# A change to a kernel

A Trainium2 kernel in raw Bass. Each change is traced through the code before it is run; then its result is given, and at the end why.

## The inputs

From the reference program:

~~~python
kernel_name = 'mk_recurrent_d2_jaxref_r8_5fe01c'
~~~

The reference program's inputs, by name, type and shape:

~~~text
L0_attn_x: float32 [32, 256, 128]
L0_attn_time_decay: float32 [128, 1]
L0_attn_time_first: float32 [128, 1]
L0_attn_time_mix: float32 [1, 1, 128]
L0_attn_Wk: float32 [128, 128]
L0_attn_Wv: float32 [128, 128]
L0_attn_Wr: float32 [128, 128]
L0_attn_Wo: float32 [128, 128]
L0_ffn_k0: bool [256, 512]
L0_ffn_k1: bool [512, 512]
L0_ffn_k2: bool [512, 128]
L0_ffn_s0: float32 []
L0_ffn_s1: float32 []
L0_ffn_s2: float32 []
L1_attn_W_in: float32 [128, 512]
L1_attn_conv_w: float32 [256, 1, 4]
L1_attn_conv_b: float32 [256]
L1_attn_W_x: float32 [256, 288]
L1_attn_W_dt: float32 [16, 256]
L1_attn_b_dt: float32 [256]
L1_attn_W_out: float32 [256, 128]
L1_ffn_shared_up: float32 [2, 64, 128]
L1_ffn_shared_down: float32 [2, 128, 64]
L1_ffn_routed_up: float32 [16, 64, 128]
L1_ffn_routed_down: float32 [16, 128, 64]
L1_ffn_router_w: float32 [16, 128]
~~~

## The kernel

This version passes the check below. Parts that the changes do not touch are left out, as marked.

~~~python
from contextlib import ExitStack
import math
import concourse.bass as bass
from concourse import mybir
ALU = mybir.AluOpType
ACT = mybir.ActivationFunctionType
AX = mybir.AxisListType
F32 = mybir.dt.float32
F16 = mybir.dt.float16
BF16 = mybir.dt.bfloat16
U8 = mybir.dt.uint8
P = 128
# ... lines 13 to 17 left out
XS = 2.0 ** 11
W0S = 2.0 ** -4
# ... lines 20 to 27 stand in the diff
b_stat b_vareps b_rstd b_centred b_xn b_xnT b_xh b_xl b_xin b_res b_rout b_u0 b_conv b_thu b_xc2 b_xch b_xcl b_thr b_r2
b_mx b_lg b_pe b_sum b_rs b_top b_fill b_rep b_gt b_gn b_g1 b_g2 b_g3 b_g4 b_gtT b_gT
b_up b_act b_high0 b_low0 b_actg b_high b_low b_gate b_down b_d b_xdt b_e b_em b_ln b_delta b_c b_cr b_b b_bx b_scan b_y b_s b_thf b_gp b_sg b_sgT b_out
stored
""".split()
def build(nc, A, out):
    B, T, C = A["L0_attn_x"].shape
    SEQ = 512 // T
    N = SEQ * T
    J = N // P
    G = B * T // N
    F = A["L0_ffn_k0"].shape[1]
    FC = F // P
    DI = A["L1_attn_W_in"].shape[1] // 2
    IC = DI // P
    DS = A["L1_attn_W_dt"].shape[0]
    TAPS = A["L1_attn_conv_w"].shape[2]
    NR, E, _ = A["L1_ffn_routed_up"].shape
    NS = A["L1_ffn_shared_up"].shape[0]
    TOP_K = 4
    UC = (NS + NR) * E // P
# ... lines 49 to 51 left out
    I_IN, I_UP, I_RW, I_WX, I_DT, I_DN, I_CW, I_CB = range(8)
    NSC = 8
    X_SC, X_IN, X_TANH, C_FAC, B_FAC, D_FAC, A_SC, F_FAC = range(8)
    x_d = A["L0_attn_x"].rearrange("b t c -> (b t) c").rearrange("(g p j) c -> g p (j c)", p=P, j=J)
    out_d = out.rearrange("b t c -> (b t) c").rearrange("(g p j) c -> g p (j c)", p=P, j=J)
    with ExitStack() as ctx:
        def sb(name, shape, dt=F32):
            return ctx.enter_context(nc.sbuf_tensor(name, shape, dt))
        sem = {n: ctx.enter_context(nc.semaphore(n)) for n in SEM_NAMES}
        bank = [ctx.enter_context(nc.psum_tensor(f"bank{i}", [P, 512], F32)) for i in range(8)]
# ... lines 62 to 64 left out
        ones = sb("ones", [P, P])
# ... lines 66 to 68 left out
        wsq = sb("wsq", [P, 4, P])
        k0_u = sb("k0_u", [P, 2, F], U8)
        k1_u = sb("k1_u", [P, FC, F], U8)
        k2_u = sb("k2_u", [P, FC, P], U8)
        scal = sb("scal", [P, 3])
        chan = sb("chan", [P, 3])
        w_in = sb("w_in", [P, 2 * DI])
        cw = sb("cw", [P, IC, TAPS])
        cb = sb("cb", [P, IC])
        bdt = sb("bdt", [P, IC])
        wx = sb("wx", [P, IC, 2 * DS + DI])
# ... lines 80 to 85 left out
        w0 = sb("w0", [P, F], F16)
        w0d = sb("w0d", [P, F])
        w1 = sb("w1", [P, FC, F], F16)
        w2 = sb("w2", [P, FC, P], F16)
        sg_ = sb("sg_", [P, 2])
        sab = sb("sab", [P, 2])
        w0c = sb("w0c", [P, 1])
        w1c = sb("w1c", [P, 2])
        c3 = sb("c3", [P, 4])
        tch = sb("tch", [P, 4])
        dec = sb("dec", [P, T])
# ... lines 97 to 102 left out
        amax = sb("amax", [P, NSC])
        pow2 = sb("pow2", [P, NSC])
        wsc = sb("wsc", [P, NSC])
        inv = sb("inv", [P, NSC])
        xinv = sb("xinv", [P, 3])
        bnd = sb("bnd", [P, 2])
        fac = sb("fac", [P, 8])
        cbs = sb("cbs", [P, IC])
        cwi = sb("cwi", [P, IC])
# ... lines 112 to 119 left out
        wbs = sb("wbs", [P, IC])
# ... lines 121 to 128 left out
        xh = sb("xh", [P, N], F16)
        xl = sb("xl", [P, N], F16)
# ... lines 131 to 133 left out
        prev = sb("prev", [P, SEQ, T])
# ... lines 135 to 140 left out
        def tile(layer, shape, dt=F32):
            size = math.prod(shape[1:]) * (2 if dt in (F16, BF16) else 4) // 4
            flat = arena[0:shape[0], used[layer]:used[layer] + size]
            used[layer] += size
            flat = flat if dt == F32 else flat.bitcast(dt)
# ... lines 146 to 190 left out
        delta = tile(1, [P, IC, N])
        cr = tile(1, [P, IC, N])
# ... lines 193 to 207 stand in the diff
        loads_b = [
            (w_in[:, :], A["L1_attn_W_in"]),
            (cw[:, :, :], A["L1_attn_conv_w"].rearrange("(k p) a t -> p k (a t)", p=P)),
            (cb[:, :], A["L1_attn_conv_b"].rearrange("(k p) -> p k", p=P)),
            (bdt[:, :], A["L1_attn_b_dt"].rearrange("(k p) -> p k", p=P)),
            (wx[:, :, :], A["L1_attn_W_x"].rearrange("(k p) m -> p k m", p=P)),
            (wdt[:, :], A["L1_attn_W_dt"]),
            (w_out[:, :, :], A["L1_attn_W_out"].rearrange("(k p) m -> p k m", p=P)),
            (up_n[:, 0, :], A["L1_ffn_shared_up"].rearrange("s e h -> (s e) h")),
            (up_n[:, 1:UC, :], A["L1_ffn_routed_up"].rearrange("(k r) e h -> (r e) k h", r=P // E)),
            (dn_n[:, 0, :].rearrange("h (s e) -> h s e", e=E), A["L1_ffn_shared_down"].rearrange("s h e -> h s e")),
            (dn_n[:, 1:UC, :].rearrange("h k (r e) -> h (k r) e", e=E),
# ... lines 220 to 226 stand in the diff
        dn_b[-1] += [(wx[:, k, 0:DS], P) for k in range(IC)]
        batches = up_b + dn_b
        UB, NB = len(up_b), len(up_b) + len(dn_b)
        assert len(up_b[-1]) == 2 and len(dn_b[-1]) == 1 + IC
        b_T, b_K, b_V, b_RX, b_Z0, b_Z1, b_S, b_F = bank
        q_T, q_Q, _, _, _, _, q_S, q_F = bank
# ... lines 233 to 236 left out
        def after(eng, semaphore, value):
            if not (isinstance(value, int) and value <= 0):
                eng.wait_ge(semaphore, value)
        def has(n):
# ... lines 241 to 256 stand in the diff
            return ap.rearrange("p (s t) -> p s t", s=SEQ)
# ... lines 258 to 263 stand in the diff
                sp.wait_ge(sem["x_loaded"], n * 16)
                sp.dma_start(xs_of(n), x_d[bass.ds(n, 1)].rearrange("g p f -> (g p) f")).then_inc(sem["x_loaded"], 16)
            with sp.Fori(0, G) as n:
                sp.wait_ge(sem["b_out"], n + 1)
                sp.dma_start(out_d[bass.ds(n, 1)].rearrange("g p f -> (g p) f"), xs_of(n)).then_inc(sem["stored"], 16)
            sp.wait_ge(sem["stored"], 16 * G)
# ... lines 270 to 275 stand in the diff
                            pattern=[[-1, P]], channel_multiplier=1).then_inc(sem["ident_ready"], 1)
            g.memset(epsc[:, :], EPS).then_inc(sem["const_ready"], 1)
            g.memset(neghalf[:, :], -0.5).then_inc(sem["const_ready"], 1)
            pool.wait_ge(sem["const_ready"], 3)
            def normalise_step(n, ph, step):
                if step == 0:
                    pool.wait_ge(sem[ph + "stat"], n + 1)
                    g.tensor_tensor(ve[:, :], mv[:, :, 1], epsc[:, :], ALU.add).then_inc(sem[ph + "vareps"], 1)
                    pool.wait_ge(sem[ph + "vareps"], n + 1)
                    g.tensor_tensor(rstd[:, :], ve[:, :], neghalf[:, :], ALU.pow).then_inc(sem[ph + "rstd"], 1)
                elif step == 1:
                    after(pool, sem[ph + "xnT"], n)
                    g.tensor_tensor(xn[:, :, :], xs_of(n).rearrange("p (j c) -> p j c", j=J),
                                    mv[:, :, 0:1].to_broadcast([P, J, P]), ALU.subtract).then_inc(sem[ph + "centred"], 1)
# ... lines 290 to 294 left out
            def normalise(n, ph):
                for step in range(3):
                    normalise_step(n, ph, step)
            normalise(0, "a_")
            g.memset(ones[:, :], 1.0).then_inc(sem["const_ready"], 1)
            g.memset(prev[:, :, 0:1], 0.0).then_inc(sem["const_ready"], 1)
            g.memset(Pk[:, :, 0:1], 0.0).then_inc(sem["const_ready"], 1)
            g.memset(Pv[:, :, 0:1], 0.0).then_inc(sem["const_ready"], 1)
# ... lines 303 to 308 stand in the diff
                    pool.wait_ge(sem["a_rec"], m + 1)
                    pool.wait_ge(sem["a_ysr"], m + 1)
# ... lines 311 to 314 left out
                if has(f):
                    pool.wait_ge(sem["a_wkc"], f + 1)
                    pool.wait_ge(sem["a_scanK"], f + 1)
                    g.tensor_tensor(seqs(wk[:, :]), seqs(wkc[:, :]), Pk[:, :, 0:T], ALU.add).then_inc(sem["a_wk"], 1)
                    pool.wait_ge(sem["a_kvc"], f + 1)
                    pool.wait_ge(sem["a_scanV"], f + 1)
                    g.tensor_tensor(seqs(wkv[:, :]), seqs(kvc[:, :]), Pv[:, :, 0:T], ALU.add).then_inc(sem["a_wkv"], 1)
# ... lines 322 to 328 stand in the diff
                    v = sel[:, :, :].rearrange("k c (h e) -> k c h e", e=E)
                    g.affine_select(out=v, in_=v, compare_op=ALU.not_equal, fill=1.0, base=-NR * b,
# ... lines 331 to 339 stand in the diff
                g.tensor_tensor(pl[:, r, :], prod[:, r, :], ph[:, r, :], ALU.subtract).then_inc(sem["b_low"], 1)
            def layer1(n):
# ... lines 342 to 353 left out
                        g.tensor_tensor(yb[:, k, :], H[:, k, :], cr[:, k, :], ALU.mult).then_inc(sem["b_y"], 1)
                if has(f):
# ... lines 356 to 362 stand in the diff
            a = nc.scalar
            for dst, src in loads_a:
                actv.dma_start(dst, src).then_inc(sem["wa_loaded"], 16)
            actv.wait_ge(sem["wa_loaded"], WA_ALL)
            a.activation(sg_[:, :], scal[:, 0:2], ACT.Sign).then_inc(sem["signs_ready"], 1)
            a.activation(tch[:, 0:1], chan[:, 0:1], ACT.Exp).then_inc(sem["chan_ready"], 1)
# ... lines 369 to 376 stand in the diff
                    after(actv, sem["a_f"], n)
                a.activation(hh[:, layer, j, :], b_Z[j % 2][:, :], ACT.Relu).then_inc(sem[("a_hi0", "a_hi1")[layer]], 1)
            def layer0(n):
                f, m = n, n - 1
                if has(f):
                    actv.wait_ge(sem["a_xnT"], f + 1)
                    after(actv, sem["a_xm"], f)
                    a.activation(prev[:, :, 1:T], seqs(b_T[:, :])[:, :, 0:T - 1], ACT.Copy,
                                 scale=tch[:, 3:4]).then_inc(sem["a_prev"], 1)
                    after(actv, sem["a_z0"], FC * f)
                    a.activation(xh[:, :], b_T[:, :], ACT.Copy, scale=XS).then_inc(sem["a_xh"], 1)
# ... lines 388 to 390 left out
                if has(f):
                    actv.wait_ge(sem["a_k"], f + 1)
                    after(actv, sem["a_ekm"], f)
                    a.activation(ek[:, :], b_K[:, :], ACT.Exp).then_inc(sem["a_ek"], 1)
                if has(m):
                    high(1, m, 2)
                if has(f):
                    actv.wait_ge(sem["a_ekm"], f + 1)
                    after(actv, sem["a_wk"], f)
                    a.activation(wkc[:, :], ekm[:, :], ACT.Copy, scale=tch[:, 2:3], bias=WK_EPS).then_inc(sem["a_wkc"], 1)
                if has(m):
                    high(1, m, 3)
                if has(f):
                    actv.wait_ge(sem["a_kv"], f + 1)
                    after(actv, sem["a_wkv"], f)
                    a.activation(kvc[:, :], kv[:, :], ACT.Copy, scale=tch[:, 2:3]).then_inc(sem["a_kvc"], 1)
# ... lines 407 to 412 left out
                    high(0, f, 1)
# ... lines 414 to 425 stand in the diff
                    w = min(UC * P - 4 * b * P, 4 * P)
                    last = a.activation(to[:, 4 * b * P:4 * b * P + w], (b_K, b_V)[i % 2][:, 0:w], ACT.Copy,
                                        scale=wsc[:, sc:sc + 1])
# ... lines 429 to 440 stand in the diff
                def step_size(k):
                    actv.wait_ge(sem["b_d"], IC * m + k + 1)
                    after(actv, sem["b_delta"], IC * m)
                    a.activation(xdt[:, k, :], (q_T, q_S)[k][:, :], ACT.Identity, scale=fac[:, D_FAC:D_FAC + 1],
# ... lines 445 to 451 left out
                def conv_input(k):
                    actv.wait_ge(sem["b_xin"], IC * f + k + 1)
                    after(actv, sem["b_conv"], IC * f * (TAPS - 1))
                    after(actv, sem["b_xc2"], IC * f)
                    a.activation(xi[:, k, :, TAPS - 1:], seqs(q_U[k][:, :]), ACT.Copy, scale=fac[:, X_IN:X_IN + 1])
                    a.activation(u[:, k, :], q_U[k][:, :], ACT.Identity, scale=cwi[:, k:k + 1],
                                 bias=cbs[:, k:k + 1]).then_inc(sem["b_u0"], 1)
# ... lines 459 to 475 left out
                    actv.wait_ge(sem["b_up"], UC * f + c + 1)
# ... lines 477 to 508 left out
                if has(f):
                    actv.wait_ge(sem["b_lg"], f + 1)
                    after(actv, sem["b_gt"], f)
                    a.activation(pe_[:, :, 0:NR], lg[:, :, :], ACT.Exp, scale=xinv[:, I_RW:I_RW + 1]).then_inc(sem["b_pe"], 1)
# ... lines 513 to 527 left out
                for c in range(UC):
# ... lines 529 to 532 left out
                    if has(f) and c in (4, 5):
# ... lines 534 to 540 stand in the diff
            v = nc.vector
            steps = [0]
            def link(ins):
                steps[0] += 1
                ins.then_inc(sem["chain"], 1)
                dve.wait_ge(sem["chain"], steps[0])
            def row_stats(n):
                for j in range(J):
                    last = v.bn_stats(st[:, j, :], x_all[:, bass.ds(n * N + j * P, P)])
                last.then_inc(sem["bn_done"], 1)
            def row_moments(ready):
                for j in range(J):
                    last = v.bn_aggr(mv[:, j, :], st[:, j, :])
                last.then_inc(ready, 1)
            dve.wait_ge(sem["x_loaded"], 16)
# ... lines 556 to 581 stand in the diff
                                       ALU.max, ALU.subtract).then_inc(sem[("a_lo0", "a_lo1")[layer]], 1)
            def layer0(n):
                f, m, t = n, n - 1, n - 2
                ahead = has(f) and has(f + 1)
                if has(f):
                    dve.wait_ge(sem["a_xh"], f + 1)
                    after(dve, sem["a_r"], f)
                    v.scalar_tensor_tensor(xm[:, :], b_T[:, :], chan[:, 2:3], prev[:, :, :].rearrange("p s t -> p (s t)"),
                                           ALU.mult, ALU.add).then_inc(sem["a_xm"], 1)
                    if ahead:
                        dve.wait_ge(sem["x_loaded"], f * 16 + 32)
                        row_stats(f + 1)
                        dve.wait_ge(sem["a_xn"], f + 1)
                        dve.wait_ge(sem["bn_done"], f + 2)
                    after(dve, sem["a_z0"], FC * f)
                    v.scalar_tensor_tensor(xl[:, :], b_T[:, :], XS, xh[:, :], ALU.mult, ALU.subtract).then_inc(sem["a_xl"], 1)
                    if ahead:
                        row_moments(sem["a_stat"])
# ... lines 600 to 607 left out
                    v.tensor_tensor(xs_of(t), xs_of(t), b_RX[:, :], ALU.add).then_inc(sem["a_x1"], 1)
# ... lines 609 to 611 left out
                    dve.wait_ge(sem["a_ek"], f + 1)
# ... lines 613 to 617 left out
                    v.tensor_tensor(kv[:, :], ekm[:, :], b_V[:, :], ALU.mult).then_inc(sem["a_kv"], 1)
# ... lines 619 to 628 left out
                if has(f):
                    dve.wait_ge(sem["a_kv"], f + 1)
# ... lines 631 to 637 left out
                if has(m):
                    dve.wait_ge(sem["a_thf"], m + 1)
                    after(dve, sem["a_sg"], m)
                    v.scalar_tensor_tensor(gp[:, :], thf[:, :], 1.0, b_F[:, :], ALU.add, ALU.mult).then_inc(sem["a_gp"], 1)
# ... lines 642 to 644 left out
                if has(m):
                    dve.wait_ge(sem["a_gp"], m + 1)
# ... lines 647 to 692 stand in the diff
                halves(w_inH[:, :], w_inL[:, :], w_in[:, :], col(wsc, I_IN))
                halves(wcH[:, :, :], wcL[:, :, :], wx[:, :, 2 * DS:], col(wsc, I_WX))
                for k in range(IC):
                    v.tensor_scalar(wb[:, k, :], ones[:, :], wbs[:, k:k + 1], 1.0 / DS, ALU.mult,
                                    ALU.mult).then_inc(sem["chain"], 1)
                    steps[0] += 1
                dve.wait_ge(sem["chain"], steps[0])
                halves(wbH[:, :, :], wbL[:, :, :], wb[:, :, :], col(wsc, I_WX))
# ... lines 701 to 706 stand in the diff
                        low, high, sc, b = (upL, upH, I_UP, i) if i < UB else (dnL, dnH, I_DN, i - UB)
                        w = min(UC * P - 4 * b * P, 4 * P)
                        part = slice(4 * b * P, 4 * b * P + w)
                        dve.wait_ge(sem["prep_high"], i + 1)
                        last = v.scalar_tensor_tensor(low[:, part], ps[:, 0:w], col(wsc, sc), high[:, part], ALU.mult, ALU.subtract)
# ... lines 712 to 714 left out
                        if i == NB - 1:
                            last = v.tensor_scalar(wxsT[:, :, :].rearrange(flat), ps[0:DS, w:w + IC * P],
                                                   wsc[0:DS, I_WX:I_WX + 1], None, ALU.mult)
                    else:
                        dve.wait_ge(sem["prep_turned"], i + 1)
                        link(v.tensor_scalar(wdp[:, :], ps[:, 0:IC * DI], col(wsc, I_DT), 2.0 ** -14 / DS, ALU.mult, ALU.mult))
# ... lines 721 to 727 stand in the diff
                for j in range(J):
# ... lines 729 to 734 left out
                v.reciprocal(rs[:, :], sm[:, :]).then_inc(sem["b_rs"], 1)
# ... lines 736 to 738 left out
            def gates(n):
                dve.wait_ge(sem["b_rep"], n + 1)
                v.tensor_tensor(gt[:, :, :], pe_[:, :, 0:NR], rep[:, :, 0:NR], ALU.subtract).then_inc(sem["b_gt"], 1)
# ... lines 742 to 749 left out
                v.tensor_tensor(gr[:, :, :], gn[:, :, :], g3[:, :, 0, :], ALU.subtract).then_inc(sem["b_g2"], 1)
                dve.wait_ge(sem["b_g2"], n + 1)
# ... lines 752 to 761 stand in the diff
                    dve.wait_ge(sem["b_u0"], IC * n + k + 1)
# ... lines 763 to 767 left out
            def layer1(n):
                f, m, t = n, n - 1, n - 2
                ahead = has(f) and has(f + 1)
                def gated(c):
                    dve.wait_ge(sem["b_act"], UC * m + c + 2)
# ... lines 773 to 806 left out
                if has(m):
                    dve.wait_ge(sem["b_high0"], m + 1)
                    v.scalar_tensor_tensor(s0l[:, :], act[:, 0, :], fac[:, A_SC:A_SC + 1], s0h[:, :], ALU.mult,
                                           ALU.subtract).then_inc(sem["b_low0"], 1)
                if has(t):
                    dve.wait_ge(sem["b_thf"], t + 1)
# ... lines 813 to 818 stand in the diff
                    gated(1)
# ... lines 820 to 828 left out
                if has(f):
                    lp = q_Q[:, 0:J * NR].rearrange("p (j r) -> p j r", r=NR)
                    if ahead:
                        dve.wait_ge(sem["bn_done"], G + f + 2)
                    dve.wait_ge(sem["b_rout"], f + 1)
                    v.tensor_reduce(mx[:, :], lp, AX.X, ALU.max).then_inc(sem["b_mx"], 1)
                    dve.wait_ge(sem["b_mx"], f + 1)
                    after(dve, sem["b_pe"], f)
                    v.tensor_tensor(lg[:, :, :], lp, mx[:, :].unsqueeze(2).to_broadcast([P, J, NR]),
                                    ALU.subtract).then_inc(sem["b_lg"], 1)
                if ahead:
                    row_moments(sem["b_stat"])
# ... lines 841 to 880 left out
                if has(f):
                    activated(1)
                    top_four(f)
# ... lines 884 to 895 stand in the diff
            def mm(ps, lhsT, rhs, start=True, stop=True):
# ... lines 897 to 901 left out
            def turn_rows(ps):
                for j in range(J):
                    last = nc.tensor.transpose(ps[:, j::J], xn[:, j, :], ident[:, :])
                return last
            def turn_back(ps):
# ... lines 907 to 913 stand in the diff
            last.then_inc(sem["square_turned"], 1)
            def layer0(n):
                f, m, t = n, n - 1, n - 2
                def hidden0(j):
# ... lines 918 to 922 left out
                    mm(b_Z[j % 2][:, :], w0[:, j * P:(j + 1) * P], xl[:, :], False, True).then_inc(sem["a_z0"], 1)
# ... lines 924 to 933 left out
                if has(f):
                    pe.wait_ge(sem["a_xn"], f + 1)
# ... lines 936 to 941 stand in the diff
                    pe.wait_ge(sem["a_thr"], at_most(t + 2))
# ... lines 943 to 945 left out
                if has(f):
                    pe.wait_ge(sem["a_xm"], f + 1)
# ... lines 948 to 955 stand in the diff
                if has(m):
                    hidden1(2)
                    hidden1(3)
                if has(f):
                    if has(t):
                        pe.wait_ge(sem["a_x1"], t + 1)
                    mm(b_RX[:, :], wsqT[:, 2, :], xm[:, :]).then_inc(sem["a_r"], 1)
                    pe.wait_ge(sem["a_xl"], f + 1)
                    if isinstance(f, int) and f == 0:
                        pe.wait_ge(sem["const_done"], 1)
# ... lines 966 to 977 left out
                if has(m):
                    pe.wait_ge(sem["a_y"], m + 1)
# ... lines 980 to 988 stand in the diff
                    col = 0
                    for src, width in batch:
                        rows, cols = src.shape[0], src.shape[1]
                        last = nc.tensor.transpose((b_K, b_V)[i % 2][0:cols, col:col + rows], src, ident[0:rows, 0:rows])
                        col += rows
                    last.then_inc(sem["prep_turned"], 1)
                pe.wait_ge(sem["prep_out"], NB)
# ... lines 996 to 1002 stand in the diff
                    mm(ps[:, :], wh[:, k, w], xch[:, k, :], k == 0, False)
# ... lines 1004 to 1006 left out
            def layer1(n):
# ... lines 1008 to 1011 left out
                def conv_in(i):
                    if has(m):
                        pe.wait_ge(sem["b_act"], UC * m + UC)
                    product_in(q_U[i], i).then_inc(sem["b_xin"], 1)
                def residual_in(i):
                    if has(m):
                        pe.wait_ge(sem["b_xdt"], IC * m + i + 1)
                    product_in((q_T, q_S)[i], IC + i).then_inc(sem["b_res"], 1)
                def steps(i):
# ... lines 1021 to 1042 left out
                    split3(q_U[c % 2][:, :], upH[:, w], upL[:, w], xh[:, :], xl[:, :]).then_inc(sem["b_up"], 1)
# ... lines 1044 to 1055 left out
                    pe.wait_ge(sem["b_xl"], f + 1)
# ... lines 1057 to 1123 left out
                    pe.wait_ge(sem["b_xn"], f + 2)
# ... lines 1125 to 1128 left out
                    turn_rows(q_T).then_inc(sem["b_xnT"], 1)
# ... lines 1130 to 1149 left out
                if has(f):
# ... lines 1151 to 1153 left out
                    for j in range(J):
                        last = nc.tensor.transpose(gps[:, j * P:(j + 1) * P], g3[:, j, :, :].rearrange("p a r -> p (a r)"),
# ... lines 1156 to 1166 stand in the diff
        "L1_attn_W_in", "L1_attn_conv_w", "L1_attn_conv_b", "L1_attn_W_x", "L1_attn_W_dt", "L1_attn_b_dt",
        "L1_attn_W_out", "L1_ffn_shared_up", "L1_ffn_shared_down", "L1_ffn_routed_up", "L1_ffn_routed_down",
# ... lines 1169 to 1186 left out
~~~

## The check

Each version is built for the chip and then run in the instruction-level simulator with its race detector on. The run must end, and the outputs must be finite and agree with the reference within bounds. A version can fail by a data race, a semaphore race, a deadlock, NaN or inf, wrong values, a read of memory that it has not written, or a refusal by the build. The simulator fills memory that was never written with NaN and refuses most reads of bytes that still belong to an earlier tile. The race detector takes semaphore waits and drains, with what follows from them, as order. Queue order serves between TensorE's matmuls and transposes, except in the row-tile case below; on another engine it does not order a compute instruction's write after an earlier compute instruction's read, whatever the distance. It also counts as data races, when nothing orders them, two engines on one PSUM bank and 32-partition quadrant, reads included; two matmuls from different row tiles of one tiling mode into one bank and quadrant; and two Pool instructions in which different Q7 cores both read or both write the same 16 partitions, the cores being counted from each operand's start partition. A wait on an engine's compute instruction covers its earlier compute instructions. Most reads of SBUF or PSUM bytes last written under another tensor's name are refused, padding included.

## Change 1, to the kernel above

~~~diff
--- before.py
+++ after.py
@@ -20,8 +20,8 @@
 W1S = 2.0 ** -9
 FS = 4.0 * 2.0 ** 2
 SEM_NAMES = """
-x_loaded wa_loaded wb_loaded ident_ready sel_ready const_ready signs_ready chan_ready chain const_done
-square_turned square_ready absmax_ready absmax_all pow2_ready scales_ready prep_turned prep_high prep_out prep_sbuf
+x_loaded wq_loaded wa_loaded wk_loaded wb_loaded ident_ready sel_ready const_ready signs_ready chan_ready chain mix_ready w1_ready const_done
+square_turned square_ready absmax_ready absmax_all scales_ready prep_turned prep_high prep_out prep_sbuf
 bn_done
 a_stat a_vareps a_rstd a_centred a_xn a_xnT a_prev a_xh a_xm a_xl a_k a_v a_r a_ek a_ekm a_kv a_scanK a_scanV
 a_wkc a_kvc a_wk a_wkv a_thr a_sr a_ysr a_rec a_y a_z0 a_z1 a_hi0 a_hi1 a_lo0 a_lo1 a_s a_f a_thf a_gp a_sg a_sgT a_x1
@@ -193,15 +193,15 @@
         bx = tile(1, [P, IC, N])
         H = tile(1, [P, IC, N])
         yb = tile(1, [P, IC, N])
-        loads_a = [(wsq[:, i, :], A["L0_attn_" + n]) for i, n in enumerate(("Wk", "Wv", "Wr", "Wo"))]
-        loads_a += [
+        loads_q = [(wsq[:, i, :], A["L0_attn_" + n]) for i, n in enumerate(("Wk", "Wv", "Wr", "Wo"))]
+        loads_q.append((k0_u[:, :, :], A["L0_ffn_k0"].rearrange("(k p) f -> p k f", p=P)))
+        loads_a = [
+            (chan[:, 2:3], A["L0_attn_time_mix"].rearrange("a b c -> c (a b)")),
             (chan[:, 0:1], A["L0_attn_time_decay"]),
             (chan[:, 1:2], A["L0_attn_time_first"]),
-            (chan[:, 2:3], A["L0_attn_time_mix"].rearrange("a b c -> c (a b)")),
-            (k0_u[:, :, :], A["L0_ffn_k0"].rearrange("(k p) f -> p k f", p=P)),
         ]
         loads_a += [(scal[:, i:i + 1], A["L0_ffn_" + n].partition_broadcast(P)) for i, n in enumerate(("s0", "s1", "s2"))]
-        loads_a += [
+        loads_k = [
             (k1_u[:, :, :], A["L0_ffn_k1"].rearrange("(k p) f -> p k f", p=P)),
             (k2_u[:, :, :], A["L0_ffn_k2"].rearrange("(k p) f -> p k f", p=P)),
         ]
@@ -220,7 +220,7 @@
              A["L1_ffn_routed_down"].rearrange("r h e -> h r e")),
             (rw_n[:, :], A["L1_ffn_router_w"]),
         ]
-        WA_ALL, WB_ALL = 16 * len(loads_a), 16 * len(loads_b)
+        WQ_ALL, WA_ALL, WK_ALL, WB_ALL = (16 * len(w) for w in (loads_q, loads_a, loads_k, loads_b))
         up_b = [[(up_n[:, c, :], P) for c in range(b, min(b + 4, UC))] for b in range(0, UC, 4)]
         dn_b = [[(dn_n[:, c, :], P) for c in range(b, min(b + 4, UC))] for b in range(0, UC, 4)]
         up_b[-1].append((rw_n[:, :], NR))
@@ -241,16 +241,17 @@
             return not isinstance(n, int) or 0 <= n < G
         def at_most(n):
             return min(n, G) if isinstance(n, int) else n
-        def bodies(eng, body, between=None):
-            body(0)
-            body(1)
-            if between:
-                between()
-            body(2)
+        def bodies(eng, body, between={}):
+            def peeled(n):
+                body(n)
+                if n in between:
+                    between[n]()
+            for n in range(3):
+                peeled(n)
             with eng.Fori(3, G - 1) as n:
                 body(n)
             for n in range(G - 1, G + 2):
-                body(n)
+                peeled(n)
         def xs_of(n):
             return x_all[:, bass.ds(n * N, N)]
         def seqs(ap):
@@ -258,6 +259,8 @@
         @block.sync
         def _(sp):
             sp.dma_start(xs_of(0), x_d[0]).then_inc(sem["x_loaded"], 16)
+            for dst, src in loads_q:
+                sp.dma_start(dst, src).then_inc(sem["wq_loaded"], 16)
             for dst, src in loads_b:
                 sp.dma_start(dst, src, allow_slow_non_contiguous=dst.shape[1] == IC).then_inc(sem["wb_loaded"], 16)
             with sp.Fori(1, G) as n:
@@ -270,6 +273,8 @@
         @block.gpsimd
         def _(pool):
             g = nc.gpsimd
+            for dst, src in loads_k:
+                pool.dma_start(dst, src).then_inc(sem["wk_loaded"], 16)
             g.memset(ident[:, :], 0.0).then_inc(sem["const_ready"], 1)
             pool.wait_ge(sem["const_ready"], 1)
             g.affine_select(out=ident[:, :], in_=ident[:, :], compare_op=ALU.not_equal, fill=1.0, base=0,
@@ -303,6 +308,10 @@
             g.memset(amax[:, :], 0.0).then_inc(sem["const_ready"], 1)
             g.memset(xi[:, :, :, 0:TAPS - 1], 0.0).then_inc(sem["const_ready"], 1)
             g.memset(pe_[:, :, NR:], -1.0).then_inc(sem["const_ready"], 1)
+            pool.wait_ge(sem["wk_loaded"], WK_ALL)
+            pool.wait_ge(sem["w1_ready"], 1)
+            g.tensor_scalar(w1[:, :, :], k1_u[:, :, :], w1c[:, 0:1], w1c[:, 1:2], ALU.mult, ALU.add)
+            g.tensor_scalar(w2[:, :, :], k2_u[:, :, :], 2.0, -1.0, ALU.mult, ALU.add).then_inc(sem["w1_ready"], 1)
             def layer0(n):
                 f, m = n, n - 1
                 if has(m):
@@ -322,7 +331,9 @@
                     pool.wait_ge(sem["a_wkv"], f + 1)
                     pool.wait_ge(sem["a_sr"], f + 1)
                     g.tensor_tensor(ysr[:, :], wkv[:, :], sr[:, :], ALU.mult).then_inc(sem["a_ysr"], 1)
-            def weights():
+            def constants():
+                pool.wait_ge(sem["absmax_ready"], NSC)
+                g.partition_all_reduce(amax[:, :], amax[:, :], P, bass.bass_isa.ReduceOp.max).then_inc(sem["absmax_all"], 1)
                 g.memset(sel[:, :, :], 0.0).then_inc(sem["sel_ready"], 1)
                 for b in range(3):
                     pool.wait_ge(sem["sel_ready"], b + 1)
@@ -331,9 +342,7 @@
                                     pattern=[[-(P // E), RC], [-1, P // E], [0, E]],
                                     channel_multiplier=1).then_inc(sem["sel_ready"], 1)
                 g.tensor_copy(identb[:, :], ident[:, :]).then_inc(sem["ident_ready"], 1)
-                pool.wait_ge(sem["absmax_ready"], NSC)
-                g.partition_all_reduce(amax[:, :], amax[:, :], P, bass.bass_isa.ReduceOp.max).then_inc(sem["absmax_all"], 1)
-            bodies(pool, layer0, weights)
+            bodies(pool, layer0, {1: constants, G - 1: lambda: normalise(0, "b_")})
             def low_gated(n, c):
                 pool.wait_ge(sem["b_high"], RC * n + c + 1)
                 r = c % RING
@@ -356,7 +365,6 @@
                     for k in range(IC):
                         pool.wait_ge(sem["b_xch"], IC * f + k + 1)
                         g.tensor_tensor(xcl[:, k, :], xc2[:, k, :], xch[:, k, :], ALU.subtract).then_inc(sem["b_xcl"], 1)
-            normalise(0, "b_")
             bodies(pool, layer1)
         @block.scalar
         def _(actv):
@@ -369,8 +377,7 @@
             actv.wait_ge(sem["chan_ready"], 1)
             a.activation(tch[:, 1:2], tch[:, 0:1], ACT.Exp, scale=-1.0).then_inc(sem["chan_ready"], 1)
             a.activation(tch[:, 2:3], chan[:, 1:2], ACT.Exp).then_inc(sem["chan_ready"], 1)
-            actv.wait_ge(sem["chan_ready"], 3)
-            actv.wait_ge(sem["const_done"], 1)
+            actv.wait_ge(sem["mix_ready"], 1)
             def high(layer, n, j):
                 actv.wait_ge(sem[("a_z0", "a_z1")[layer]], FC * n + j + 1)
                 if layer:
@@ -414,12 +421,15 @@
                 if has(m):
                     actv.wait_ge(sem["a_f"], m + 1)
                     after(actv, sem["a_gp"], m)
+                    if isinstance(m, int) and m == 0:
+                        actv.wait_ge(sem["const_done"], 1)
                     a.activation(thf[:, :], b_F[:, :], ACT.Tanh, scale=c3[:, 2:3]).then_inc(sem["a_thf"], 1)
                 if has(f):
                     high(0, f, 2)
                     high(0, f, 3)
             def weights():
-                actv.wait_ge(sem["pow2_ready"], 1)
+                turned_high(0)
+                actv.wait_ge(sem["scales_ready"], 1)
                 for i in range(NB):
                     actv.wait_ge(sem["prep_turned"], i + 1)
                     to, sc, b = (upH, I_UP, i) if i < UB else (dnH, I_DN, i - UB)
@@ -429,12 +439,11 @@
                     if i == UB - 1:
                         last = a.activation(rwH[:, :], (b_K, b_V)[i % 2][:, w:w + NR], ACT.Copy, scale=wsc[:, I_RW:I_RW + 1])
                     last.then_inc(sem["prep_high"], 1)
-                actv.wait_ge(sem["scales_ready"], 1)
-            bodies(actv, layer0, weights)
             def turned_high(n):
                 actv.wait_ge(sem["b_xnT"], n + 1)
                 after(actv, sem["b_up"], UC * n)
                 a.activation(xh[:, :], q_T[:, :], ACT.Copy, scale=XS).then_inc(sem["b_xh"], 1)
+            bodies(actv, layer0, {G: weights})
             GELU_SET, EXP_SET = "gelu_and_others", "natural_log_exp_and_others"
             def layer1(n):
                 f, m, t = n, n - 1, n - 2
@@ -534,7 +543,6 @@
                         high_xc(c - 4)
                 if has(f) and has(f + 1):
                     turned_high(f + 1)
-            turned_high(0)
             bodies(actv, layer1)
         @block.vector
         def _(dve):
@@ -556,26 +564,30 @@
             row_stats(0)
             dve.wait_ge(sem["bn_done"], 1)
             row_moments(sem["a_stat"])
+            def links(*instructions):
+                for ins in instructions:
+                    steps[0] += 1
+                    ins.then_inc(sem["chain"], 1)
+                dve.wait_ge(sem["chain"], steps[0])
+            dve.wait_ge(sem["wa_loaded"], WA_ALL)
+            v.tensor_scalar(tch[:, 3:4], chan[:, 2:3], -1.0, 1.0, ALU.mult, ALU.add).then_inc(sem["mix_ready"], 1)
+            dve.wait_ge(sem["signs_ready"], 1)
+            v.tensor_scalar(w1c[:, 0:1], sg_[:, 1:2], 2.0 * W1S, None, ALU.mult)
+            v.tensor_scalar(w1c[:, 1:2], sg_[:, 1:2], -W1S, None, ALU.mult).then_inc(sem["w1_ready"], 1)
+            dve.wait_ge(sem["wq_loaded"], WQ_ALL)
+            links(v.tensor_scalar(w0c[:, :], sg_[:, 0:1], 2.0 * W0S, None, ALU.mult),
+                  v.tensor_tensor(w0d[:, :], k0_u[:, 0, :], k0_u[:, 1, :], ALU.subtract),
+                  v.tensor_tensor(sab[:, :], scal[:, 0:2], sg_[:, :], ALU.mult))
+            links(v.tensor_scalar(w0[:, :], w0d[:, :], w0c[:, 0:1], None, ALU.mult),
+                  v.tensor_tensor(c3[:, 0:1], sab[:, 0:1], sab[:, 1:2], ALU.mult))
             dve.wait_ge(sem["square_turned"], 1)
             v.tensor_copy(wsqT[:, :, :].rearrange("p a b -> p (a b)"), b_S[:, :]).then_inc(sem["square_ready"], 1)
-            dve.wait_ge(sem["wa_loaded"], WA_ALL)
-            dve.wait_ge(sem["signs_ready"], 1)
-            link(v.tensor_scalar(tch[:, 3:4], chan[:, 2:3], -1.0, 1.0, ALU.mult, ALU.add))
-            link(v.tensor_scalar(w0c[:, :], sg_[:, 0:1], 2.0 * W0S, None, ALU.mult))
-            link(v.tensor_tensor(w0d[:, :], k0_u[:, 0, :], k0_u[:, 1, :], ALU.subtract))
-            link(v.tensor_scalar(w0[:, :], w0d[:, :], w0c[:, 0:1], None, ALU.mult))
-            link(v.tensor_scalar(w1c[:, 0:1], sg_[:, 1:2], 2.0 * W1S, None, ALU.mult))
-            link(v.tensor_scalar(w1c[:, 1:2], sg_[:, 1:2], -W1S, None, ALU.mult))
-            link(v.tensor_tensor(sab[:, :], scal[:, 0:2], sg_[:, :], ALU.mult))
-            link(v.tensor_tensor(c3[:, 0:1], sab[:, 0:1], sab[:, 1:2], ALU.mult))
-            link(v.scalar_tensor_tensor(c3[:, 1:2], c3[:, 0:1], FS, scal[:, 2:3], ALU.mult, ALU.mult))
-            link(v.tensor_scalar(c3[:, 2:3], c3[:, 1:2], 0.5, None, ALU.mult))
-            dve.wait_ge(sem["const_ready"], 7)
+            dve.wait_ge(sem["const_ready"], 4)
             dve.wait_ge(sem["chan_ready"], 3)
-            link(v.tensor_scalar(dec[:, 0:P], ones[:, :], tch[:, 1:2], None, ALU.mult))
-            link(v.tensor_scalar(dec[:, P:T], ones[:, 0:T - P], tch[:, 1:2], None, ALU.mult))
-            v.tensor_scalar(w1[:, :, :], k1_u[:, :, :], w1c[:, 0:1], w1c[:, 1:2], ALU.mult, ALU.add)
-            v.tensor_scalar(w2[:, :, :], k2_u[:, :, :], 2.0, -1.0, ALU.mult, ALU.add).then_inc(sem["const_done"], 1)
+            links(v.scalar_tensor_tensor(c3[:, 1:2], c3[:, 0:1], FS, scal[:, 2:3], ALU.mult, ALU.mult),
+                  v.tensor_scalar(dec[:, 0:P], ones[:, :], tch[:, 1:2], None, ALU.mult),
+                  v.tensor_scalar(dec[:, P:T], ones[:, 0:T - P], tch[:, 1:2], None, ALU.mult))
+            v.tensor_scalar(c3[:, 2:3], c3[:, 1:2], 0.5, None, ALU.mult).then_inc(sem["const_done"], 1)
             def low(layer, n, j):
                 dve.wait_ge(sem[("a_hi0", "a_hi1")[layer]], FC * n + j + 1)
                 v.scalar_tensor_tensor(hl[:, layer, j, :], b_Z[j % 2][:, :], 0.0, hh[:, layer, j, :],
@@ -647,46 +659,57 @@
                     dve.wait_ge(sem["a_s"], m + 1)
                     after(dve, sem["a_sgT"], m)
                     v.scalar_tensor_tensor(sg[:, :], b_S[:, :], c3[:, 2:3], gp[:, :], ALU.mult, ALU.mult).then_inc(sem["a_sg"], 1)
-            def weights():
+            def magnitudes():
+                flat = "p a b -> p (a b)"
                 dve.wait_ge(sem["wb_loaded"], WB_ALL)
                 dve.wait_ge(sem["const_ready"], 10)
-                flat = "p a b -> p (a b)"
                 for i, w in ((I_IN, w_in[:, :]), (I_UP, up_n[:, :, :].rearrange(flat)), (I_RW, rw_n[:, :]),
                              (I_WX, wx[:, :, :].rearrange(flat)), (I_DT, wdt[:, :]), (I_DN, dn_n[:, :, :].rearrange(flat)),
                              (I_CW, cw[:, :, :].rearrange(flat)), (I_CB, cb[:, :])):
                     v.tensor_reduce(amax[0:w.shape[0], i:i + 1], w, AX.X, ALU.max,
                                     apply_absolute_value=True).then_inc(sem["absmax_ready"], 1)
-                link(v.tensor_reduce(wbs[:, :], wx[:, :, DS:2 * DS], AX.X, ALU.add))
+            def col(t, i):
+                return t[:, i:i + 1]
+            def scales():
+                flat = "p a b -> p (a b)"
                 dve.wait_ge(sem["absmax_all"], 1)
-                def col(t, i):
-                    return t[:, i:i + 1]
                 def pow2_of(dst, src):
-                    link(v.tensor_scalar(src, src, 1e-12, None, ALU.max))
-                    link(v.tensor_scalar(dst.bitcast(mybir.dt.int32), src.bitcast(mybir.dt.int32), 0x7F800000,
-                                         None, ALU.bitwise_and))
-                link(v.scalar_tensor_tensor(col(bnd, 0), col(amax, I_CW), float(TAPS * P), col(amax, I_IN), ALU.mult, ALU.mult))
-                link(v.tensor_tensor(col(bnd, 0), col(bnd, 0), col(amax, I_CB), ALU.add))
-                pow2_of(pow2[:, :], amax[:, :])
-                pow2_of(col(bnd, 1), col(bnd, 0))
-                link(v.tensor_scalar(inv[:, :], pow2[:, :], 2.0 ** -13, None, ALU.mult))
-                link(v.reciprocal(wsc[:, :], inv[:, :]))
-                v.tensor_scalar(xinv[:, :], inv[:, 0:3], 1.0 / XS, None, ALU.mult).then_inc(sem["pow2_ready"], 1)
-                link(v.tensor_scalar(col(fac, A_SC), col(wsc, I_UP), 2.0 ** (15 - 13) / (2 * P), None, ALU.mult))
-                link(v.tensor_scalar(col(fac, X_SC), col(bnd, 1), 2.0 ** -13, None, ALU.mult))
-                link(v.reciprocal(col(bnd, 0), col(fac, X_SC)))
-                link(v.tensor_tensor(col(fac, X_IN), col(xinv, I_IN), col(bnd, 0), ALU.mult))
-                link(v.tensor_scalar(cwi[:, :], cw[:, :, TAPS - 1], col(fac, X_IN), None, ALU.mult))
-                link(v.tensor_scalar(cbs[:, :], cb[:, :], col(bnd, 0), None, ALU.mult))
-                link(v.tensor_scalar(col(fac, X_TANH), col(xinv, I_IN), 0.5, None, ALU.mult))
-                link(v.scalar_tensor_tensor(col(fac, C_FAC), col(inv, I_WX), 0.25, col(fac, X_SC), ALU.mult, ALU.mult))
-                link(v.tensor_tensor(col(fac, C_FAC), col(fac, C_FAC), col(xinv, I_IN), ALU.mult))
-                link(v.scalar_tensor_tensor(col(fac, B_FAC), col(inv, I_WX), 0.25 * DS, col(fac, X_SC), ALU.mult, ALU.mult))
-                link(v.tensor_tensor(col(fac, B_FAC), col(fac, B_FAC), col(fac, X_SC), ALU.mult))
-                link(v.scalar_tensor_tensor(col(fac, D_FAC), col(inv, I_WX), 0.5 * DS * 2.0 ** 14, col(inv, I_DT), ALU.mult, ALU.mult))
-                link(v.tensor_tensor(col(fac, D_FAC), col(fac, D_FAC), col(fac, X_SC), ALU.mult))
-                link(v.reciprocal(col(fac, F_FAC), col(fac, A_SC)))
-                link(v.scalar_tensor_tensor(col(fac, F_FAC), col(fac, F_FAC), 0.5, col(inv, I_DN), ALU.mult, ALU.mult))
-                v.tensor_scalar(col(fac, X_SC), col(fac, X_SC), 0.5, None, ALU.mult).then_inc(sem["scales_ready"], 1)
+                    return v.tensor_scalar(dst.bitcast(mybir.dt.int32), src.bitcast(mybir.dt.int32), 0x7F800000,
+                                           None, ALU.bitwise_and)
+                links(v.scalar_tensor_tensor(col(bnd, 0), col(amax, I_CW), float(TAPS * P), col(amax, I_IN), ALU.mult, ALU.mult),
+                      v.tensor_reduce(wbs[:, :], wx[:, :, DS:2 * DS], AX.X, ALU.add))
+                links(v.tensor_tensor(col(bnd, 0), col(bnd, 0), col(amax, I_CB), ALU.add),
+                      v.tensor_scalar(pow2[:, :], amax[:, :], 1e-12, None, ALU.max))
+                links(v.tensor_scalar(col(bnd, 0), col(bnd, 0), 1e-12, None, ALU.max), pow2_of(pow2[:, :], pow2[:, :]))
+                links(pow2_of(col(bnd, 1), col(bnd, 0)),
+                      v.tensor_scalar(inv[:, :], pow2[:, :], 2.0 ** -13, None, ALU.mult))
+                links(v.tensor_scalar(col(fac, X_SC), col(bnd, 1), 2.0 ** -14, None, ALU.mult),
+                      v.tensor_scalar(col(bnd, 1), col(bnd, 1), 2.0 ** -13, None, ALU.mult),
+                      v.reciprocal(wsc[:, :], inv[:, :]),
+                      v.tensor_scalar(xinv[:, :], inv[:, 0:3], 1.0 / XS, None, ALU.mult))
+                links(v.tensor_scalar(col(fac, A_SC), col(wsc, I_UP), 2.0 ** (15 - 13) / (2 * P), None, ALU.mult),
+                      v.reciprocal(col(bnd, 0), col(bnd, 1)),
+                      v.tensor_scalar(col(fac, X_TANH), col(xinv, I_IN), 0.5, None, ALU.mult),
+                      v.scalar_tensor_tensor(col(fac, C_FAC), col(inv, I_WX), 0.25, col(bnd, 1), ALU.mult, ALU.mult),
+                      v.scalar_tensor_tensor(col(fac, B_FAC), col(inv, I_WX), 0.25 * DS, col(bnd, 1), ALU.mult, ALU.mult),
+                      v.scalar_tensor_tensor(col(fac, D_FAC), col(inv, I_WX), 0.5 * DS * 2.0 ** 14, col(inv, I_DT),
+                                             ALU.mult, ALU.mult))
+                links(v.tensor_tensor(col(fac, X_IN), col(xinv, I_IN), col(bnd, 0), ALU.mult),
+                      v.tensor_scalar(cbs[:, :], cb[:, :], col(bnd, 0), None, ALU.mult),
+                      v.tensor_tensor(col(fac, C_FAC), col(fac, C_FAC), col(xinv, I_IN), ALU.mult),
+                      v.tensor_tensor(col(fac, B_FAC), col(fac, B_FAC), col(bnd, 1), ALU.mult),
+                      v.tensor_tensor(col(fac, D_FAC), col(fac, D_FAC), col(bnd, 1), ALU.mult),
+                      v.reciprocal(col(fac, F_FAC), col(fac, A_SC)))
+                v.tensor_scalar(cwi[:, :], cw[:, :, TAPS - 1], col(fac, X_IN), None, ALU.mult)
+                v.scalar_tensor_tensor(col(fac, F_FAC), col(fac, F_FAC), 0.5, col(inv, I_DN), ALU.mult,
+                                       ALU.mult).then_inc(sem["scales_ready"], 1)
+            def matrices():
+                flat = "p a b -> p (a b)"
+                dve.wait_ge(sem["scales_ready"], 1)
+                dve.wait_ge(sem["a_xn"], G)
+                row_stats(0)
+                dve.wait_ge(sem["bn_done"], G + 1)
+                row_moments(sem["b_stat"])
                 def halves(high, low, src, factor):
                     link(v.tensor_scalar(high, src, factor, None, ALU.mult))
                     return v.scalar_tensor_tensor(low, src, factor, high, ALU.mult, ALU.subtract)
@@ -701,6 +724,9 @@
                 dve.wait_ge(sem["sel_ready"], 4)
                 v.tensor_scalar(sel[:, :, :], sel[:, :, :], fac[0:3 * NR, A_SC:A_SC + 1], None,
                                 ALU.mult).then_inc(sem["prep_sbuf"], 1)
+            def turned_matrices():
+                flat = "p a b -> p (a b)"
+                turned_low(0)
                 for i in range(NB + 1):
                     ps = (b_K, b_V)[i % 2]
                     if i < NB:
@@ -721,7 +747,11 @@
                         link(v.tensor_copy(wdH[:, :, :].rearrange(flat), wdp[:, :]))
                         last = v.tensor_tensor(wdL[:, :, :].rearrange(flat), wdp[:, :], wdH[:, :, :].rearrange(flat), ALU.subtract)
                     last.then_inc(sem["prep_out"], 1)
-            bodies(dve, layer0, weights)
+            def turned_low(n):
+                dve.wait_ge(sem["b_xh"], n + 1)
+                after(dve, sem["b_up"], UC * n)
+                v.scalar_tensor_tensor(xl[:, :], q_T[:, :], XS, xh[:, :], ALU.mult, ALU.subtract).then_inc(sem["b_xl"], 1)
+            bodies(dve, layer0, {0: magnitudes, 2: scales, G - 1: matrices, G: turned_matrices})
             def top_four(n):
                 dve.wait_ge(sem["b_pe"], n + 1)
                 v.reduce_sum(sm[:, :], pe_[:, :, 0:NR], AX.X).then_inc(sem["b_sum"], 1)
@@ -752,10 +782,6 @@
                 v.tensor_copy(g3[:, :, 1, :], gr[:, :, :]).then_inc(sem["b_g3"], 1)
                 dve.wait_ge(sem["b_g3"], n + 1)
                 v.tensor_tensor(g3[:, :, 2, :], gr[:, :, :], g3[:, :, 1, :], ALU.subtract).then_inc(sem["b_g4"], 1)
-            def turned_low(n):
-                dve.wait_ge(sem["b_xh"], n + 1)
-                after(dve, sem["b_up"], UC * n)
-                v.scalar_tensor_tensor(xl[:, :], q_T[:, :], XS, xh[:, :], ALU.mult, ALU.subtract).then_inc(sem["b_xl"], 1)
             def conv(n, k, t):
                 i = (IC * n + k) * (TAPS - 1) + t
                 if t == 0:
@@ -813,6 +839,8 @@
                     v.scalar_tensor_tensor(gp[:, :], thf[:, :], 1.0, q_F[:, :], ALU.add, ALU.mult).then_inc(sem["b_gp"], 1)
                 if ahead:
                     dve.wait_ge(sem["b_xn"], f + 1)
+                    if isinstance(f, int) and f == G - 2:
+                        dve.wait_ge(sem["a_x1"], G)
                     row_stats(f + 1)
                 if has(m):
                     gated(0)
@@ -884,12 +912,6 @@
                     gates(f)
                 if ahead:
                     turned_low(f + 1)
-            dve.wait_ge(sem["a_x1"], G)
-            dve.wait_ge(sem["a_xn"], G)
-            row_stats(0)
-            dve.wait_ge(sem["bn_done"], G + 1)
-            row_moments(sem["b_stat"])
-            turned_low(0)
             bodies(dve, layer1)
         @block.tensor
         def _(pe):
@@ -907,7 +929,7 @@
                 for j in range(J):
                     last = nc.tensor.transpose(ps[:, j * P:(j + 1) * P], sg[:, j::J], ident[:, :])
                 return last
-            pe.wait_ge(sem["wa_loaded"], WA_ALL)
+            pe.wait_ge(sem["wq_loaded"], WQ_ALL)
             pe.wait_ge(sem["ident_ready"], 1)
             for i in range(4):
                 last = nc.tensor.transpose(b_S[:, i * P:(i + 1) * P], wsq[:, i, :], ident[:, :])
@@ -936,6 +958,8 @@
                     after(pe, sem["a_xl"], f)
                     turn_rows(b_T).then_inc(sem["a_xnT"], 1)
                 if has(m):
+                    if isinstance(m, int) and m == 0:
+                        pe.wait_ge(sem["w1_ready"], 2)
                     hidden1(0)
                 if has(t):
                     pe.wait_ge(sem["a_sg"], t + 1)
@@ -948,8 +972,6 @@
                     if isinstance(f, int) and f == 0:
                         pe.wait_ge(sem["square_ready"], 1)
                     after(pe, sem["a_ek"], f)
-                    if isinstance(f, int) and f == 2:
-                        pe.wait_ge(sem["prep_out"], NB + 1)
                     mm(b_K[:, :], wsqT[:, 0, :], xm[:, :]).then_inc(sem["a_k"], 1)
                     after(pe, sem["a_kv"], f)
                     mm(b_V[:, :], wsqT[:, 1, :], xm[:, :]).then_inc(sem["a_v"], 1)
@@ -980,9 +1002,8 @@
                     after(pe, sem["a_sg"], m)
                     mm(b_S[:, :], wsqT[:, 3, :], ya[:, :]).then_inc(sem["a_s"], 1)
             def weights():
-                pe.wait_ge(sem["wb_loaded"], WB_ALL)
-                pe.wait_ge(sem["a_ek"], 2)
-                pe.wait_ge(sem["a_kv"], 2)
+                pe.wait_ge(sem["b_xn"], 1)
+                turn_rows(q_T).then_inc(sem["b_xnT"], 1)
                 for i, batch in enumerate(batches):
                     if i >= 2:
                         pe.wait_ge(sem["prep_out"], i - 1)
@@ -996,7 +1017,7 @@
                 for k in range(IC):
                     last = mm((b_K, b_V)[NB % 2][:, k * DI:(k + 1) * DI], wxsT[:, k, :], wdt[:, :])
                 last.then_inc(sem["prep_turned"], 1)
-            bodies(pe, layer0, weights)
+            bodies(pe, layer0, {G: weights})
             def xc_product(ps, wh, wl, i):
                 w = slice(i * P, (i + 1) * P)
                 for k in range(IC):
@@ -1156,11 +1177,10 @@
                                                    identb[:, :])
                     last.then_inc(sem["b_gtT"], 1)
             pe.wait_ge(sem["a_x1"], G)
+            pe.wait_ge(sem["prep_out"], NB + 1)
             pe.wait_ge(sem["prep_sbuf"], 1)
             pe.wait_ge(sem["ident_ready"], 2)
             pe.wait_ge(sem["sel_ready"], 4)
-            pe.wait_ge(sem["b_xn"], 1)
-            turn_rows(q_T).then_inc(sem["b_xnT"], 1)
             bodies(pe, layer1)
 _INS = ["L0_attn_x", "L0_attn_time_decay", "L0_attn_time_first", "L0_attn_time_mix", "L0_attn_Wk", "L0_attn_Wv",
         "L0_attn_Wr", "L0_attn_Wo", "L0_ffn_k0", "L0_ffn_k1", "L0_ffn_k2", "L0_ffn_s0", "L0_ffn_s1", "L0_ffn_s2",
~~~

### Trace

1. Hunks in order.
- Semaphores: adds `wq_loaded`, `wk_loaded`, `mix_ready`, `w1_ready`; drops `pow2_ready`.
- Loads are split into `loads_q` (sync), `loads_a` (scalar), `loads_k` (gpsimd), each with its own total.
- `bodies` takes a dictionary of hooks run after peeled bodies 0, 1, 2, G-1, G, G+1.
- Pool: issues `loads_k`; builds `w1`, `w2` from `k1_u`, `k2_u`; `constants` runs after body 1, `normalise(0, "b_")` after body G-1.
- Scalar: `const_done` is replaced by `mix_ready`, with `const_done` awaited at m == 0; `weights` moves to hook G with `turned_high(0)` inside it.
- Vector: the constant chain is regrouped with `links`; `const_ready` falls from 7 to 4; scale preparation is regrouped over `bnd`, `fac`, `pow2`, `inv`; hooks at 0, 2, G-1, G.
- TensorE: `wq_loaded`; `w1_ready` 2 before `hidden1(0)`; `weights` at hook G on `b_K`, `b_V`, `q_T`; `prep_out` awaited before layer 1.

2. Loads. `wsq` and `k0_u` arrive under `wq_loaded`. TensorE waits `WQ_ALL` = 5*16 = 80 before transposing `wsq`, and Vector waits 80 before reading `k0_u`. `chan` and `scal` are six loads, 96, awaited by Scalar and by Vector. `k1_u`, `k2_u` total 32, awaited by Pool. Every wait is for the full total of its group, so no partial DMA count is relied on. This closes.

3. `w1_ready`. Vector writes both `w1c` columns, and the second write increments to 1; Pool waits 1 and then raises it to 2 with `w2`; TensorE waits 2 before layer-0 body 1. Pool's increment follows Vector's by that wait, so value 1 has one producer. Pool reads SBUF uint8 and writes SBUF fp16, with `[P, 1]` scalars; no PSUM is touched. Closed.

4. Does lowering `const_ready` from 7 to 4 lose an order? Pool's increments in program order are: `ident` 1, `epsc` 2, `neghalf` 3, `ones` 4, `prev[:, :, 0:1]` 5, `Pk` 6, `Pv` 7, `amax` 8, `xi` 9, `pe_` 10. The old 7 therefore covered `prev`, and the new 4 stops at `ones`, which suffices for `dec` only.

5. Who reads `prev` column 0 first? Vector body 0 does `dve.wait_ge(sem["a_xh"], f + 1)`, skips `after(dve, sem["a_r"], 0)`, then issues `v.scalar_tensor_tensor(xm[:, :], b_T[:, :], chan[:, 2:3], prev[:, :, :]...`. That reads all T columns, column 0 included. Scalar writes only `prev[:, :, 1:T]`.

6. Could another chain carry the memset to that read? `a_xh` 1 comes from Scalar, whose waits before it are `wa_loaded`, `chan_ready`, `mix_ready` 1 and `a_xnT` 1. `mix_ready` comes from Vector itself, early, before its `const_ready` wait. `a_xnT` comes from TensorE after `wq_loaded`, `ident_ready` 1 and `a_xn` 1.
   Pool issues `normalise(0, "a_")`, the source of `a_xn` 1, before the `ones` and `prev` memsets, so `a_xn` 1 covers neither. `ident_ready` 1 is earlier still. `const_ready` 4 is the `ones` memset, one instruction before `prev`.
   `w1_ready` 2 does follow the `prev` memset, but it is awaited by TensorE at n = 1, after body 0. The `const_ready` 10 wait sits in `magnitudes`, run after Vector body 0. No printed wait orders Pool's write of `prev[:, :, 0:1]` before this read: a write-read pair on two engines, unordered. In the old code Vector's wait for 7 supplied the order.

7. Could timing make it harmless? The `prev` memset is short and probably lands long before `xm`, so values may well be right. The detector judges by waits, however, and the Trainium skill's big picture says engines are independent and synchronize only through semaphores. The race stands.

8. The regrouped `links` in `scales`: is each group free of internal dependences? One group holds `v.tensor_scalar(col(fac, X_SC), col(bnd, 1), 2.0 ** -14, ...)` followed by `v.tensor_scalar(col(bnd, 1), col(bnd, 1), 2.0 ** -13, ...)`. Arguments are evaluated in turn, so both are issued before `links` attaches increments and waits once. The second overwrites `bnd` column 1, which the first reads, with no wait between them. The check says queue order does not order a write after an earlier read on Vector. This is a second unordered pair, met after body 2.

9. The other groups. `pow2` is in place in one instruction; `wbs` is separate from `bnd`. In the group after `X_SC`, the reads are of `bnd` 1 and `xinv`, and `bnd` 0 is written after its earlier readers were awaited. In the next group `X_IN`, `cbs`, `C_FAC`, `B_FAC`, `D_FAC`, `F_FAC` write distinct columns. `cwi` reads `X_IN` after the wait. The first constant groups also write distinct tiles. These close.

10. Numbers: `X_SC` was `bnd1 * 2^-13` and finally halved; it is now `bnd1 * 2^-14`, with the unhalved value held in `bnd` 1 for `C_FAC`, `B_FAC`, `D_FAC`. Same values.

11. Hooks and deadlock. Vector `magnitudes` (after 0) feeds Pool `constants` (after 1), which feeds Vector `scales` (after 2). Vector `matrices` (after G-1) awaits `a_xn` G, issued by Pool in the layer-0 flow, then posts `b_stat`; Pool normalises after body G-1; TensorE hook G awaits `b_xn` 1, then Scalar's `turned_high(0)` and Vector's `turned_low(0)` follow. No printed cycle appears. Some bodies are left out, so the full slack cannot be counted.

12. Ranking. The `prev` race of steps 4 to 6 occurs in the first layer-0 body on Vector and holds on every schedule as an absent order. The `bnd` write after read comes later and is of the same class. No earlier build refusal or hang is visible. The forecast is a data race, first on `prev[:, :, 0:1]`.

Verdict before the run: it fails with a data race (chance of passing: 4 in 100).

### Result

The version failed with a data race.

~~~text
RaceCondition: Single-core race (core 0)
READ(prev) without proper synchronization with prior op WRITE(prev) which is Pool instruction #17, but this READ is only synchronized with Pool instructions through #16.
Prior Instruction I-134 :  PL Memset out=[dt.float32@prev_set:[[512, 128], [256, 2]]] mode=Const constant=0  update:S[const_ready]++1
Current Instruction I-1406 : DVE TensorScalarPtr wait:S[a_xh]>=1 out=[dt.float32@arena_set:[[23552, 128], [1, 512]]] in=[dt.float32@bank0_set:[[512, 128], [1, 512]], dt.float32@chan_set+2:[[3, 128], [1, 1]], dt.float32@prev_set:[[512, 128], [1, 512]]] op0=AluOpType.mult reverse0=False op1=AluOpType.add reverse1=False apply_transpose=False is_tensor_scalar_addr=False is_scalar_tensor_tensor=True is_tensor_tensor_scan=False negate_second_output=False  update:S[a_xm]++1
~~~

## Trying a fix

Steps 4 to 6 found it: Pool #17 is the memset of `prev`, increment 5 of `const_ready`, and the wait for 4 reaches only #16, the `ones` memset. A wait for 7 also covers `Pk` and `Pv` again. Step 8's overwrite of `bnd` column 1 is mended too.

~~~diff
--- before.py
+++ after.py
@@ -583,5 +583,5 @@
             dve.wait_ge(sem["square_turned"], 1)
             v.tensor_copy(wsqT[:, :, :].rearrange("p a b -> p (a b)"), b_S[:, :]).then_inc(sem["square_ready"], 1)
-            dve.wait_ge(sem["const_ready"], 4)
+            dve.wait_ge(sem["const_ready"], 7)
             dve.wait_ge(sem["chan_ready"], 3)
             links(v.scalar_tensor_tensor(c3[:, 1:2], c3[:, 0:1], FS, scal[:, 2:3], ALU.mult, ALU.mult),
@@ -684,9 +684,9 @@
                 links(pow2_of(col(bnd, 1), col(bnd, 0)),
                       v.tensor_scalar(inv[:, :], pow2[:, :], 2.0 ** -13, None, ALU.mult))
-                links(v.tensor_scalar(col(fac, X_SC), col(bnd, 1), 2.0 ** -14, None, ALU.mult),
-                      v.tensor_scalar(col(bnd, 1), col(bnd, 1), 2.0 ** -13, None, ALU.mult),
+                links(v.tensor_scalar(col(bnd, 1), col(bnd, 1), 2.0 ** -13, None, ALU.mult),
                       v.reciprocal(wsc[:, :], inv[:, :]),
                       v.tensor_scalar(xinv[:, :], inv[:, 0:3], 1.0 / XS, None, ALU.mult))
-                links(v.tensor_scalar(col(fac, A_SC), col(wsc, I_UP), 2.0 ** (15 - 13) / (2 * P), None, ALU.mult),
+                links(v.tensor_scalar(col(fac, X_SC), col(bnd, 1), 0.5, None, ALU.mult),
+                      v.tensor_scalar(col(fac, A_SC), col(wsc, I_UP), 2.0 ** (15 - 13) / (2 * P), None, ALU.mult),
                       v.reciprocal(col(bnd, 0), col(bnd, 1)),
                       v.tensor_scalar(col(fac, X_TANH), col(xinv, I_IN), 0.5, None, ALU.mult),
~~~

Pool raises `const_ready` to 7 before it waits for `w1_ready`, so the stronger wait closes no cycle and orders `prev` before `xm`. `X_SC` now reads the scaled `bnd` column 1 one awaited group later and takes half of it, which is the same power of two. `links` counts its own instructions, so the totals hold. The main risk is another lost order in left-out lines, around the moved hooks. Chance of passing: 77 in 100.

The patched version passed the check.

The pass confirms that the wait for 7 orders `prev` before `xm`. It cures the fault and gives up only the lowered threshold: `dec` again waits for three more memsets, though 5 would cover `prev`. Whether 5 would do for the whole kernel was not run: Pool reads column 0 of `Pk` and `Pv` after its own memsets, and what else orders those reads rests partly on left-out lines. No message names `bnd`, so mending it rests on the check's rule for a write after an earlier read on one engine; the hunk keeps the value. The patched version was not run on a chip.

## Why change 1 failed

The deciding rule is the check's: order between engines comes from semaphore waits and what follows from them, not from how soon a short memset is likely to end. Before the change, Vector's wait for `const_ready` 7 gave that order. The Trainium skill's big-picture page calls unsynchronised access to the same memory a real hazard, so a chip could read a stale column 0; whether its timing would allow it was not tried.

The trace in hindsight. Steps 4 to 6 decided it, with the right count, pair and missing order.

Step 8 says of `bnd` column 1: "This is a second unordered pair". That follows from the check's rule, since the two instructions have no wait between them. The failing run stopped at `prev`, and the patched version removed the pair, so neither of these runs reported it.

The recounts hold: 80, 96 and 32 for the loads, and 1 to 10 for `const_ready`. Step 11's doubt about a hang, which rested partly on left-out bodies, is settled by the patched version, which also bears out what step 9 concludes about the groups that the patch left alone and the values of step 10. Two slips change nothing: step 3 puts TensorE's wait for `w1_ready` 2 before body 1, though it stands inside that body, before `hidden1(0)`; and step 9's list of reads in the group after `X_SC` omits `wsc` and `inv`, which were written in earlier, awaited groups.

To carry over. When a wait on a shared counting semaphore is lowered to what the next instructions need, list every increment between the old and new values and find, for each buffer so released, the later reads and writes that the old wait ordered, on any engine, and a remaining order that covers each.
